# A change to a kernel

A Trainium2 kernel in raw Bass. Each change is traced through the code before it is run; then its result is given, and at the end why.

## The inputs

From the reference program:

~~~python
kernel_name = 'mk_vit_tower_cls_d1_tok_img768_r4_0d3323'
~~~

The reference program's inputs, by name, type and shape:

~~~text
x: float32 [16, 128, 128, 3]
cls_tok: float32 [1, 1, 192]
L0_tok_W: float32 [768, 192]
L0_tok_b: float32 [192]
L0_attn_w_qkv: float32 [192, 768]
L0_attn_temp: float32 [12, 1]
L0_attn_w_out: float32 [768, 192]
L0_attn_b_out: float32 [192]
L0_ffn_ln1_g: float32 [192]
L0_ffn_ln1_b: float32 [192]
L0_ffn_W1: float32 [768, 192]
L0_ffn_b1: float32 [768]
L0_ffn_ln2_g: float32 [768]
L0_ffn_ln2_b: float32 [768]
L0_ffn_W2: float32 [192, 768]
L0_ffn_b2: float32 [192]
L0_ffn_sparsity: float32 []
~~~

## The kernel

This version passes the check below. Parts that the changes do not touch are left out, as marked.

~~~python
from contextlib import ExitStack
import numpy as np
import concourse.bass as bass
from concourse import mybir
from concourse.alu_op_type import AluOpType as ALU
ACT = mybir.ActivationFunctionType
AX = mybir.AxisListType
F32 = mybir.dt.float32
BF16 = mybir.dt.bfloat16
I32 = mybir.dt.int32
F16 = mybir.dt.float16
U16 = mybir.dt.uint16
P = 128
# ... lines 14 to 16 left out
D = 192
HALF = D // 2
HID = 768
C = HID // P
HEADS = 12
IPT = P // PATCHES
TILES = BATCH // IPT
EPS = 1e-5
N_W = HID * D
WCOLS = N_W // P
HI_ROUNDS = 15
LO_ROUNDS = 16
ROUNDS = HI_ROUNDS + LO_ROUNDS
FOLD = SEQ // 2
BIG = 3.0e38
ROUND_MAGIC = 1.5 * 2.0 ** 23
# ... lines 33 to 41 stand in the diff
def head_row(h):
    c = h // 2
    return 32 * (c % 4) + 2 * (c // 4) + h % 2
def vit_block(nc, x_t, cls_tok, tok_w, rows3, w_qkv, temp_cols, w_out, ln1_gb, w1_flat, w1_t, b1,
              ln2_gb, w2_t, sparsity, head_cols, rows_ident, out):
    ctx = ExitStack()
    with ctx:
        def sb(name, shape, dt=F32):
            return ctx.enter_context(nc.sbuf_tensor(name, shape, dt))
        def pb(name, shape, dt=F32):
            return ctx.enter_context(nc.psum_tensor(name, shape, dt))
        def sem(name):
            return ctx.enter_context(nc.semaphore(name))
        x_sb = sb("x_sb", [P, TILES, C, P])
        tokw_sb = sb("tokw_sb", [P, C, D])
        rows3_sb = sb("rows3_sb", [P, 3, D])
        tokb_sb, bout_sb, b2_sb = (rows3_sb[:, i, :] for i in range(3))
        wqkv_sb = sb("wqkv_sb", [HALF, 2, HID])
        wout_sb = sb("wout_sb", [P, C, D])
# ... lines 61 to 68 left out
        ones = sb("ones", [P, P])
# ... lines 70 to 73 left out
        h0 = sb("h0", [P, TILES, D])
        h0c = sb("h0c", [BATCH, D])
        hn = sb("hn", [P, 2, D])
# ... lines 77 to 99 left out
        h1 = sb("h1", [P, TILES, D])
        h1c = sb("h1c", [BATCH, D])
        yn = sb("yn", [P, 2, D])
        ync = sb("ync", [BATCH, D])
# ... lines 104 to 107 left out
        w1q = sb("w1q", [HALF + 1, 2, HID])
        w1t_sb = sb("w1t_sb", [HALF, 2, HID])
# ... lines 110 to 117 stand in the diff
        crow = sb("crow", [P, D])
        gl = sb("gl", [P, 2, C, P + BATCH])
# ... lines 120 to 123 left out
        fin = sb("fin", [P, 2, D])
        w1f_sb = sb("w1f_sb", [P, WCOLS])
        w2f_sb = sb("w2f_sb", [P, C, D])
        w2f = w2f_sb[:, :, :].rearrange("p c n -> p (c n)")
        flat = [w1f_sb[:, :], w2f]
        absw = sb("absw", [P, 2, WCOLS])
        hi16 = sb("hi16", [P, 2, WCOLS], U16)
        lo16 = sb("lo16", [P, 2, WCOLS], U16)
        wide = sb("wide", [P, 2, WCOLS])
        cmask = sb("cmask", [P, 2, WCOLS], BF16)
        asum = sb("asum", [P, 2])
        part = sb("part", [P, 4], F16)
        signs = sb("signs", [P, WCOLS - ONES_COLS], BF16)
        cand_off = sb("cand_off", [P, 2])
        cand = sb("cand", [P, 2])
        turn = sb("turn", [P, 2])
        stepc = sb("stepc", [P, 1])
# ... lines 141 to 146 stand in the diff
        ps_w = pb("ps_w", [P, 2, 512])
        ps_b = pb("ps_b", [P, 2, 512])
        ps_l = pb("ps_l", [P, 512])
        ps_o = pb("ps_o", [P, 512])
        ps_t = pb("ps_t", [P, 512])
# ... lines 152 to 157 stand in the diff
        row_in = sem("row_in")
        flat_in = [sem("w1_flat_in"), sem("w2_flat_in")]
        q_in = sem("q_in")
        wqkv_in = sem("wqkv_in")
        attn_in = sem("attn_in")
        ffn_in = sem("ffn_in")
        memsets = sem("memsets")
        ones_set = sem("ones_set")
        tok_done = sem("tok_done")
        h0_ready = sem("h0_ready")
# ... lines 168 to 216 left out
        abs_done = sem("abs_done")
        halves_ready = sem("halves_ready")
        q_step = sem("q_step")
        cand_ready = sem("cand_ready")
        mask_ready = sem("mask_ready")
        part_done = sem("part_done")
        part_copied = sem("part_copied")
# ... lines 224 to 237 stand in the diff
        rows_done = sem("rows_done")
        rows_ready = sem("rows_ready")
        N_ATTN = 3
        N_FFN = 4
        CLS = TILES
# ... lines 243 to 250 stand in the diff
            return t, CLS_WITH if t == CLS else t, col, n, h1c[:] if t == CLS else h1[:, t, :]
        def last_job(t):
# ... lines 253 to 255 left out
        def stores_before(i, j):
            return sum(1 if t == CLS else IPT for t, _, _ in JOBS[i:j:2])
        @block.sync
        def _(sp):
            sp.dma_start(x_sb[:, 0], x_t[0]).then_inc(x_in[0], 16)
            sp.dma_start(flat[0], w1_flat).then_inc(flat_in[0], 16)
            sp.dma_start(h0c[:], cls_tok.partition_broadcast(BATCH)).then_inc(row_in, 16)
            sp.dma_start(rows3_sb[:], rows3.partition_broadcast(P)).then_inc(row_in, 16)
# ... lines 264 to 268 left out
            sp.dma_start(w1t_sb[:], w1_t).then_inc(ffn_in, 16)
            sp.dma_start(w1q[HALF:HALF + 1, 1, :], b1).then_inc(ffn_in, 16)
            sp.dma_start(ln1gb_sb[:], ln1_gb).then_inc(ffn_in, 16)
            sp.dma_start(ln2gb_sb[:], ln2_gb).then_inc(ffn_in, 16)
            for i, (t, _, n) in enumerate(JOBS):
# ... lines 274 to 280 left out
            for i in range(2):
                sp.wait_ge(stored[i], 16 * stores_before(i, NJ))
# ... lines 283 to 289 stand in the diff
            return ps_w if j % 2 == 0 else ps_b
        def contract_bank(j):
            return ps_t if j % 2 == 0 else ps_o
# ... lines 293 to 295 left out
        def _(pe):
            def count(r, both=False):
                pe.wait_ge(mask_ready, r + 1)
                for m in range(2):
                    chunks = MCH if both or m == 0 else ONES_CH
                    for k in range(chunks):
                        last = nc.tensor.matmul(cnt_part[:, m:m + 1], cmask[:, m, k * P:(k + 1) * P],
                                                twos_bf[:, 0:1], start=(k == 0), stop=(k == chunks - 1))
                last.then_inc(part_done, 1)
            def total(r, both=False):
                pe.wait_ge(part_copied, r + 1)
                if not both:
                    nc.tensor.matmul(cnt_all, ones_bf[:], half_n[:], start=True, stop=False)
                    nc.tensor.matmul(cnt_all, ones_bf[:], part[:, 0:2], start=False, stop=False)
                    last = nc.tensor.matmul(cnt_all, ones_bf[:], part[:, 2:4], start=False, stop=True)
                else:
                    last = nc.tensor.matmul(cnt_all, ones_bf[:], part[:, 0:4:3], start=True, stop=True)
                last.then_inc(count_done, 1)
            def embed(t, ks):
# ... lines 315 to 322 stand in the diff
                    last = nc.tensor.matmul(dst, x_sb[:, t, k, :], tokw_sb[:, k, :],
                                            start=(k == 0), stop=(k == C - 1))
                if ks[-1] == C - 1:
                    last.then_inc(tok_done, 1)
# ... lines 327 to 335 left out
            def project(t, cs):
                if cs[0] == 0:
                    pe.wait_ge(hT_ready, t + 2)
                    if t == 0:
                        pe.wait_ge(wqkv_in, 16)
                    else:
                        pe.wait_ge(w_copied, t)
                n = P + 1 if t == 0 else P
                at = t * P + (t > 0)
                for c in cs:
                    for k in range(2):
                        last = nc.tensor.matmul(ps_w[:, c // 3, (c % 3) * n:(c % 3 + 1) * n],
                                                wqkv_sb[:, k, c * P:(c + 1) * P], hT_all[:, k, at:at + n],
                                                start=(k == 0), stop=(k == 1))
                if cs[-1] == C - 1:
# ... lines 351 to 357 stand in the diff
                        j = 2 * (c % 3) + b
                        g = 32 * (c % 4)
                        last = nc.tensor.matmul(ps_l[g:g + 32, b * SEQ:(b + 1) * SEQ],
# ... lines 361 to 363 left out
            def spread(t, cs):
                if cs[0] == 0:
                    pe.wait_ge(pi_ready, t + 1)
                    if t == 0:
                        pe.wait_ge(h0_ready, TILES)
# ... lines 369 to 371 left out
                for c in cs:
                    last = nc.tensor.matmul(ps_b[:, c // 3, (c % 3) * 2 * (SEQ + 1):(c % 3 + 1) * 2 * (SEQ + 1)],
# ... lines 374 to 377 left out
            def combine(t, cs):
# ... lines 379 to 384 left out
                for c in cs:
                    last = nc.tensor.matmul(ps_o[:, 0:D], oT[:, t % 2, c, :], wout_sb[:, c, :],
# ... lines 387 to 389 left out
            def combine_cls():
                pe.wait_ge(ocls_ready, TILES)
                pe.wait_ge(h1_ready, TILES)
                for c in range(C):
                    last = nc.tensor.matmul(ps_o[0:BATCH, 0:D], ocls[:, c, :], wout_sb[:, c, :],
                                            start=(c == 0), stop=(c == C - 1))
                last.then_inc(out_done, 1)
            def beta_row():
                pe.wait_ge(tern_step, 4)
                pe.wait_ge(bet_ready, 1)
                for c in range(C):
                    nc.tensor.matmul(ps_t[:, 0:D], bet_b[:, c, :], w2q[:, c, :], start=(c == 0), stop=(c == C - 1))
            def column_sums():
                pe.wait_ge(w2g_ready, C)
                for c in range(C):
                    last = nc.tensor.matmul(ps_t[:, D:2 * D], ones[:], w2g[:, c, 0:D],
# ... lines 406 to 425 left out
            def hidden(t):
                n = width(t)
                pe.wait_ge(yT_ready, 2 * (t + 1))
                if t == 0:
                    pe.wait_ge(tern_step, 2)
# ... lines 431 to 441 left out
            def contract(i):
# ... lines 443 to 451 left out
                for c in range(C):
                    nc.tensor.matmul(dst[0:n, 0:D + 1], gl[:, ht % 2, c, at:at + n], w2g[:, c, :],
                                     start=(c == 0), stop=(c == C - 1))
                pe.wait_ge(gsum_ready, ht + 1)
                nc.tensor.matmul(dst[0:n, D + 1:D + 2], gsum[:, ht % 2, at:at + n], ones[:, 0:1],
                                 start=True, stop=True).then_inc(ffn_done, 1)
            pe.wait_ge(ones_set, 4)
# ... lines 459 to 507 stand in the diff
                if s >= 2:
                    combine(s - 2, range(2, 3))
# ... lines 510 to 527 stand in the diff
            combine(TILES - 2, range(C))
            turn_yn(1)
# ... lines 530 to 537 left out
            for t in range(1, TILES):
# ... lines 539 to 542 left out
                    contract(last_job(t) - 1)
                if t + 2 < TILES:
# ... lines 545 to 552 stand in the diff
            act.dma_start(hcols_sb[:], head_cols).then_inc(attn_in, 16)
            def signs_of(r):
                act.wait_ge(cand_ready, cands(r))
                if r == 0:
                    act.wait_ge(halves_ready, 2)
                keys = hi16 if r < HI_ROUNDS else lo16
                with nc.allow_low_precision(reason="whole numbers up to WCOLS are exact in float16"):
                    nc.scalar.activation(signs[:], keys[:, 1, ONES_COLS:], ACT.Sign, bias=cand[:, 1:2], scale=-1.0,
                                         accum_out=part[:, 1:2])
# ... lines 562 to 595 left out
            def exps(t):
                act.wait_ge(nmx_ready, t + 1)
                for b in range(IPT):
                    nc.scalar.activation(ex[:, b, :], ps_l[:, b * SEQ:(b + 1) * SEQ], ACT.Exp, bias=nmx[:, b:b + 1],
                                         accum_out=sm[:, b:b + 1]).then_inc(exp_done, 1)
            def scale_pi(t):
# ... lines 602 to 604 left out
                for b in range(IPT):
                    nc.scalar.activation(pi[:, b, 0:SEQ], ex[:, b, :], ACT.Copy, scale=rsm[:, b:b + 1],
                                         accum_out=sp[:, 0, b:b + 1]).then_inc(pi_scaled, 1)
# ... lines 608 to 619 left out
            def gamma_w2():
                act.wait_ge(gb_ready, 2)
                act.wait_ge(tern_step, 4)
                for c in range(C):
                    nc.scalar.activation(w2g[:, c, 0:D], w2q[:, c, :], ACT.Copy, scale=gb2_s[:, 0, c:c + 1])\
                        .then_inc(w2g_ready, 1)
            for r in range(EARLY):
                signs_of(r)
                copy_part(r)
            for t in range(TILES):
                r = EARLY + t
# ... lines 631 to 633 left out
                if t == PROJECT_0 + 1:
                    act.wait_ge(w_done, 1)
                    nc.scalar.copy(wcls[:], ps_w[:, :, 0:3 * (P + 1)].rearrange("p k (c n) -> p k c n", n=P + 1)
                                   [:, :, :, P]).then_inc(wcls_copied, 1)
# ... lines 638 to 671 stand in the diff
            gamma_w2()
            for t in range(1, TILES):
                gelu(t)
        @block.gpsimd
        def _(pool):
            def rstd_front(f):
# ... lines 678 to 682 left out
                nc.gpsimd.tensor_scalar(rs0[0:n, i, 0:1], mv0[0:n, i, 1:2], EPS, None, ALU.add).then_inc(rs0_step, 1)
# ... lines 684 to 686 left out
            def add_bias(f):
                pool.wait_ge(hn_ready, f + 1)
                if f == 0:
                    nc.gpsimd.tensor_tensor(h0c[:], h0c[:], bout_sb[0:BATCH, :], ALU.add).then_inc(bias_in_h0, 1)
                else:
                    nc.gpsimd.tensor_tensor(h0[:, f - 1, :], h0[:, f - 1, :], bout_sb, ALU.add)\
                        .then_inc(bias_in_h0, 1)
            def spread_cls():
                pool.wait_ge(wcls_copied, 1)
                for i in range(2):
                    for b in range(IPT):
# ... lines 698 to 700 left out
                        nc.gpsimd.tensor_tensor(
                            wsq[:, i, :, :, PATCHES].rearrange("p k (c b) -> p k c b", b=IPT)[:, :, :, b],
                            wcls[:], wcls[:], ALU.mult).then_inc(wcls_spread, 1)
            def dots(t):
# ... lines 705 to 707 left out
                nc.gpsimd.tensor_tensor(wwp[:], w_s[:, t % 2], wp[:, t % 2], ALU.mult).then_inc(wwp_ready, 1)
                pool.wait_ge(wwp_ready, t + 1)
                nc.gpsimd.tensor_tensor(wwp[:, :, :, 0:FOLD], wwp[:, :, :, 0:FOLD], wwp[:, :, :, SEQ - FOLD:SEQ],
                                        ALU.add).then_inc(wwp_folded, 1)
            def plus_one(t):
                pool.wait_ge(ds_ready, t + 1)
                pool.wait_ge(inv_sum_ready, t + 1)
                nc.gpsimd.tensor_tensor(att[:, 0, :], ds[:], inv_sum[:], ALU.mult).then_inc(att_step, 1)
                pool.wait_ge(att_step, 2 * t + 1)
                nc.gpsimd.tensor_scalar(att[:, 1, :], att[:, 0, :], -1.0, -1.0, ALU.mult, ALU.add)\
                    .then_inc(att_step, 1)
            def attend(t):
# ... lines 720 to 724 left out
                nc.gpsimd.tensor_tensor(dst, src[:, :, 0:PATCHES],
                                        att[:, 2, :].unsqueeze(2).to_broadcast([P, 12, PATCHES]), ALU.mult)\
                    .then_inc(oT_ready, 1)
                nc.gpsimd.tensor_tensor(ocls[:, :, IPT * t:IPT * (t + 1)],
                                        src[:, :, PATCHES].rearrange("p (c b) -> p c b", b=IPT),
                                        att[:, 2, :].rearrange("p (c b) -> p c b", b=IPT), ALU.mult)\
                    .then_inc(ocls_ready, 1)
            def rstd_mid(t):
                n = BATCH if t == CLS else P
                pool.wait_ge(st1_step, 2 * t + 2)
                nc.gpsimd.tensor_scalar(rs1[0:n, t, 0:1], mv1[0:n, t, 1:2], 1.0 + EPS, EPS * EPS, ALU.mult, ALU.add)\
# ... lines 736 to 739 left out
            def moments(i):
# ... lines 741 to 745 left out
                nc.gpsimd.tensor_tensor(ms[0:n, b, 0:1], mom[0:n, b, 0:1], mom[0:n, b, 0:1], ALU.mult)\
                    .then_inc(ms_step, 1)
                pool.wait_ge(ms_step, 5 * i + 1)
                nc.gpsimd.tensor_tensor(ms[0:n, b, 1:2], mom[0:n, b, 1:2], ms[0:n, b, 0:1], ALU.subtract)\
                    .then_inc(ms_step, 1)
                pool.wait_ge(ms_step, 5 * i + 2)
                nc.gpsimd.tensor_scalar(ms[0:n, b, 0:1], ms[0:n, b, 1:2], 0.0, EPS, ALU.max, ALU.add)\
# ... lines 753 to 757 left out
                nc.gpsimd.tensor_tensor(ms[0:n, b, 3:4], mom[0:n, b, 0:1], ms[0:n, b, 2:3], ALU.mult)\
                    .then_inc(ms_step, 1)
            def add_crow(i):
# ... lines 761 to 766 left out
                nc.gpsimd.tensor_tensor(h, h, crow[0:n, :], ALU.add).then_inc(crow_in_h1, 1)
            nc.gpsimd.memset(neg_half[:], -0.5).then_inc(memsets, 1)
            nc.gpsimd.memset(w2g[:, :, D:D + 1], 1.0).then_inc(memsets, 1)
            pool.wait_ge(memsets, 3)
            pool.wait_ge(row_in, 32)
            rstd_front(0)
            add_bias(0)
# ... lines 774 to 779 stand in the diff
                if t >= 2:
                    rstd_mid(t - 2)
                dots(t)
                if t == LAST_ROUNDS:
# ... lines 784 to 795 left out
        def _(dve):
            nc.vector.memset(ones[:], 1.0).then_inc(ones_set, 1)
# ... lines 798 to 800 left out
            nc.vector.memset(half_n[:, 1:2], float(WCOLS - ONES_COLS)).then_inc(ones_set, 1)
# ... lines 802 to 805 left out
            nc.vector.memset(cand_off[:, 1:2], 0.0)
            def first_cands(rounds):
# ... lines 808 to 813 stand in the diff
                nc.vector.tensor_scalar(hi16[:, m, :], v[:, :, 1], 0x7FFF, None, ALU.bitwise_and)\
                    .then_inc(halves_ready, 1)
            def masks(r):
                dve.wait_ge(cand_ready, cands(r))
                keys = hi16 if r < HI_ROUNDS else lo16
                if r == 0:
                    dve.wait_ge(halves_ready, 2)
                nc.vector.tensor_scalar(cmask[:, 0, :], keys[:, 0, :], cand[:, 0:1], None, ALU.is_lt)
                nc.vector.tensor_scalar(cmask[:, 1, 0:ONES_COLS], keys[:, 1, 0:ONES_COLS], cand[:, 1:2], None,
                                        ALU.is_lt).then_inc(mask_ready, 1)
            def turn_of(r):
                dve.wait_ge(count_done, r + 1)
                nc.vector.tensor_scalar(turn[:], cnt_all, col(8), 0.5, ALU.is_le, ALU.subtract)\
                    .then_inc(turn_step, 1)
            def next_cand(r):
                dve.wait_ge(turn_step, r + 1)
                dve.wait_ge(step_halved, r + 1)
                nc.vector.scalar_tensor_tensor(cand[:], turn[:], stepc[:], cand[:], ALU.mult, ALU.add)\
                    .then_inc(cand_ready, 1)
            def halve(r):
                if r != HI_ROUNDS - 1:
                    nc.vector.tensor_scalar(stepc[:], stepc[:], 0.5, None, ALU.mult).then_inc(step_halved, 1)
# ... lines 836 to 854 stand in the diff
                if r == HI_ROUNDS - 1:
                    low_keys()
# ... lines 857 to 883 stand in the diff
                    dve.wait_ge(h0_ready, f)
                nc.vector.bn_stats(st0[0:n, f % 2, :], h0c[:] if f == 0 else h0[:, f - 1, :]).then_inc(st0_step, 1)
# ... lines 886 to 889 left out
            def take_tok(t):
                dve.wait_ge(tok_done, t + 1)
                src = embed_bank(t)[:, 0:D]
                nc.vector.tensor_tensor(h0[:, t, :], src, tokb_sb, ALU.add).then_inc(h0_ready, 1)
            def norm_front(f):
                n = BATCH if f == 0 else P
                i = f % 2
                src = h0c[:] if f == 0 else h0[:, f - 1, :]
                dve.wait_ge(rs0_step, 2 * f + 2)
                if f >= 2:
                    dve.wait_ge(hn_turned, f - 1)
                nc.vector.tensor_scalar(hn[0:n, i, :], src, mv0[0:n, i, 0:1], rs0[0:n, i, 1:2],
                                        ALU.subtract, ALU.mult).then_inc(hn_ready, 1)
            def temp_cols_in():
                dve.wait_ge(attn_in, 16 * N_ATTN)
                nc.vector.tensor_tensor(tcols[:], hcols_sb[:], temp_sb[:], ALU.mult).then_inc(tcols_ready, 1)
            def norms(t):
                dve.wait_ge(wsq_ready, t + 1)
                if t == 0:
                    dve.wait_ge(wcls_spread, 4 * IPT)
                nc.vector.tensor_reduce(n2[:], wsq[:, t % 2].rearrange("p k j n -> p (k j) n"), AX.X, ALU.add)\
                    .then_inc(norm_step, 1)
            def guard_norms(t):
                dve.wait_ge(norm_step, 3 * t + 1)
                nc.vector.tensor_scalar(inv[:, 0, :], n2[:], 1e-24, None, ALU.max).then_inc(norm_step, 1)
            def invert_norms(t):
                dve.wait_ge(norm_step, 3 * t + 2)
                nc.vector.reciprocal(inv[:, 1, :], inv[:, 0, :]).then_inc(norm_step, 1)
            def place_norms(t):
                dve.wait_ge(norm_step, 3 * t + 3)
                if t == 0:
                    dve.wait_ge(tcols_ready, 1)
                if t >= 1:
                    dve.wait_ge(logits_done, t)
                nc.vector.tensor_tensor(invm[:, :, :].rearrange("p (c b) h -> p c b h", b=IPT),
                                        tcols[:, :, :].unsqueeze(2).to_broadcast([P, C, IPT, 32]),
                                        inv[:, 1, :].rearrange("p (c b) -> p c b", b=IPT).unsqueeze(3)
                                        .to_broadcast([P, C, IPT, 32]), ALU.mult).then_inc(invm_ready, 1)
            def row_max(t):
                dve.wait_ge(logits_done, t + 1)
                nc.vector.tensor_reduce(nmx[:], ps_l[:, 0:IPT * SEQ].rearrange("p (b n) -> p b n", n=SEQ),
# ... lines 931 to 934 left out
            def sum_guard(t):
                dve.wait_ge(pi_scaled, 2 * (t + 1))
                nc.vector.tensor_scalar(sp[:, 1, :], sp[:, 0, :], 1e-8, None, ALU.add).then_inc(sp_ready, 1)
# ... lines 938 to 940 left out
            def spread_view():
                return ps_b[:, :, 0:6 * (SEQ + 1)].rearrange("p k (j n) -> p k j n", n=SEQ + 1)
            def weigh(t):
# ... lines 944 to 947 left out
                nc.vector.tensor_tensor(wp[:, t % 2], w_s[:, t % 2], spread_view()[:, :, :, 0:SEQ], ALU.mult)\
# ... lines 949 to 953 left out
            def sum_dots(t):
# ... lines 955 to 957 left out
                nc.vector.tensor_reduce(ds[:], wwp[:, :, :, 0:SEQ - FOLD].rearrange("p k j n -> p (k j) n"),
                                        AX.X, ALU.add).then_inc(ds_ready, 1)
# ... lines 960 to 964 left out
            def take_out(t):
# ... lines 966 to 969 left out
                nc.vector.tensor_tensor(h1[:, t, :] if t < TILES else h1c[:], ps_o[0:n, 0:D], src, ALU.add)\
# ... lines 971 to 981 left out
            def sel_op(ins):
                done[0] += 1
                ins.then_inc(sel_step2, 1)
                dve.wait_ge(sel_step2, done[0])
            def lower_statistic():
                dve.wait_ge(cand_ready, ROUNDS + 2)
                sel_op(nc.vector.tensor_tensor(bits[:, 0, :], cand[:], cand_off[:], ALU.subtract))
                sel_op(nc.vector.tensor_copy(bits[:, 1, :], hi_f[:]))
                sel_op(nc.vector.tensor_scalar(bits[:, 2, :], bits[:, 1, :], 16, None, ALU.logical_shift_left))
                sel_op(nc.vector.tensor_tensor(bits[:, 3, :], bits[:, 2, :], bits[:, 0, :], ALU.bitwise_or))
                dve.wait_ge(abs_done, 2)
                for m in range(2):
                    last = nc.vector.tensor_scalar(cmask[:, m, :], absw[:, m, :], s_lo[:, m:m + 1], None, ALU.is_le)
                last.then_inc(mask_ready, 1)
            def next_statistic():
                for m in range(2):
                    sel_op(nc.vector.tensor_scalar(wide[:, m, :], absw[:, m, :], s_lo[:, m:m + 1], BIG,
                                                   ALU.is_le, ALU.mult))
                for m in range(2):
                    nc.vector.tensor_tensor_reduce(out=wide[:, m, :], in0=wide[:, m, :], in1=absw[:, m, :],
                                                   scale=1.0, scalar=BIG, op0=ALU.add, op1=ALU.min,
                                                   accum_out=sel[:, 0, m:m + 1]).then_inc(sel_step2, 1)
                    done[0] += 1
                dve.wait_ge(sel_step2, done[0])
                nc.vector.tensor_scalar(sel[:, 1, :], sel[:, 0, :], -1.0, None, ALU.mult).then_inc(next_ready, 1)
            def thresholds():
                dve.wait_ge(count_done, ROUNDS + 1)
                sel_op(nc.vector.tensor_scalar(sel[:, 5, :], cnt_all, 0.5, None, ALU.mult))
                nc.vector.tensor_scalar(sel[:, 3, :], sel[:, 5, :], col(5), None, ALU.is_gt).then_inc(sel_step, 1)
                dve.wait_ge(sel_step, 1)
                sel_op(nc.vector.tensor_tensor(sel[:, 4, :], sel[:, 3, :], s_lo, ALU.mult))
                sel_op(nc.vector.tensor_scalar(sel[:, 5, :], sel[:, 3, :], 1.0, None, ALU.subtract))
                dve.wait_ge(next_all, 1)
                sel_op(nc.vector.tensor_tensor(sel[:, 6, :], sel[:, 5, :], sel[:, 2, :], ALU.mult))
                sel_op(nc.vector.tensor_tensor(sel[:, 7, :], sel[:, 4, :], sel[:, 6, :], ALU.add))
                sel_op(nc.vector.tensor_scalar(sel[:, 8, :], s_lo, col(6), None, ALU.mult))
# ... lines 1018 to 1025 stand in the diff
                return sel[0:n, 11, m:m + 1]
            def ternary_1():
                dve.wait_ge(ffn_in, 16 * N_FFN)
                nc.vector.tensor_scalar(w1neg[:], w1t_sb[:], below(0, HALF), None, ALU.is_lt).then_inc(tern_step, 1)
                dve.wait_ge(tern_step, 1)
# ... lines 1031 to 1041 stand in the diff
            def spread_beta():
                dve.wait_ge(gb_ready, 2)
                nc.vector.tensor_copy(bet_b[:], gb2_s[:, 1, :].unsqueeze(2).to_broadcast([P, C, P]))\
                    .then_inc(bet_ready, 1)
            def common_rows():
                dve.wait_ge(rows_done, 1)
                nc.vector.tensor_tensor(crow[:], ps_t[:, 0:D], b2_sb, ALU.add).then_inc(rows_ready, 1)
                nc.vector.tensor_scalar(cg[:], ps_t[:, D:2 * D], -1.0, None, ALU.mult).then_inc(rows_ready, 1)
            def norm_mid(t):
# ... lines 1051 to 1054 left out
                nc.vector.tensor_scalar(dst, src, mv1[0:n, t, 0:1], rs1[0:n, t, 1:2], ALU.subtract, ALU.mult)\
                    .then_inc(ync_ready if t == CLS else yn_ready, 1)
            def take_yT(t):
# ... lines 1058 to 1061 left out
                for k in range(2):
                    nc.vector.tensor_scalar(yT[0:HALF, t % 2, k, 0:n],
                                            ffn_turn_bank(t)[0:HALF, 128 + k * n:128 + (k + 1) * n],
                                            gb1_s[:, 0, k:k + 1], gb1_s[:, 1, k:k + 1], ALU.mult, ALU.add)\
                        .then_inc(yT_ready, 1)
            def sum_squares(t):
# ... lines 1068 to 1071 left out
                nc.vector.tensor_reduce(gsum[:, t % 2, 0:n], glsq[:, t % 2, :, 0:n].rearrange("p c n -> p n c"),
                                        AX.X, ALU.add).then_inc(gsum_ready, 1)
            def take_moments(i):
# ... lines 1075 to 1078 left out
                nc.vector.tensor_scalar(mom[0:n, i % 2, :], contract_bank(i)[0:n, D:D + 2], 1.0 / HID, None, ALU.mult)\
                    .then_inc(mom_ready, 1)
            def finish(i):
# ... lines 1082 to 1087 left out
                nc.vector.scalar_tensor_tensor(fin[0:n, b, :], cg[0:n, :], ms[0:n, b, 3:4], h, ALU.mult, ALU.add)\
                    .then_inc(fin_step, 1)
# ... lines 1090 to 1146 stand in the diff
                    lower_statistic()
                if ahead:
# ... lines 1149 to 1165 stand in the diff
                    stats_mid(s - 2)
                    aggr_mid(s - 2)
# ... lines 1168 to 1180 stand in the diff
            sum_dots(TILES - 1)
            norm_mid(2)
# ... lines 1183 to 1205 left out
def kernel(x, cls_tok, L0_tok_W, L0_tok_b, L0_attn_w_qkv, L0_attn_temp, L0_attn_w_out, L0_attn_b_out, L0_ffn_ln1_g,
# ... lines 1207 to 1221 left out
    ins = {
        "x_t": img.transpose(2, 1, 0, 3),
        "cls_tok": np.asarray(cls_tok).reshape(D),
# ... lines 1225 to 1230 left out
        "w1_flat": np.asarray(L0_ffn_W1).reshape(P, WCOLS),
# ... lines 1232 to 1235 left out
        "sparsity": np.asarray(L0_ffn_sparsity).reshape(1),
# ... lines 1237 to 1241 left out
    for name, a in ins.items():
# ... lines 1243 to 1245 left out
    out = nc.dram_tensor("out_0", (BATCH, SEQ, D), F32, kind="ExternalOutput").ap()
# ... lines 1247 to 1249 left out
~~~

## The check

Each version is built for the chip and then run in the instruction-level simulator with its race detector on. The run must end, and the outputs must be finite and agree with the reference within bounds. A version can fail by a data race, a semaphore race, a deadlock, NaN or inf, wrong values, a read of memory that it has not written, or a refusal by the build. The simulator fills memory that was never written with NaN and refuses most reads of bytes that still belong to an earlier tile.

## Change 1, to the kernel above

~~~diff
--- before.py
+++ after.py
@@ -33,9 +33,9 @@
 MCH = WCOLS // P
 ONES_CH = 4
 ONES_COLS = ONES_CH * P
-EARLY = 1
-ATTN_PLAN = [4, 4, 4, 4, 4, 2]
-assert EARLY + TILES + sum(ATTN_PLAN) == ROUNDS
+EARLY = 2
+ATTN_PLAN = [(0, 1, 2, 3), (0, 2, 3), (0, 1, 2, 3), (0, 1, 2, 3), (0, 1, 2, 3), (0, 1)]
+assert EARLY + TILES + sum(map(len, ATTN_PLAN)) == ROUNDS
 LAST_ROUNDS = len(ATTN_PLAN) - 1
 PROJECT_0 = 3
 CLS_WITH = 3
@@ -110,8 +110,9 @@
         w1neg = sb("w1neg", [HALF, 2, HID])
         gb1_s = sb("gb1_s", [HALF, 2, 2])
         gb2_s = sb("gb2_s", [P, 2, C])
-        w2q = sb("w2q", [P, C, D])
-        w2neg = sb("w2neg", [P, C, D])
+        w2_work = sb("w2_work", [P, 2, WCOLS])
+        hi_value = w2_work[:, :, :]
+        w2q, w2neg = (w2_work[:, i, :].rearrange("p (c n) -> p c n", n=D) for i in range(2))
         w2g = sb("w2g", [P, C, D + 1])
         bet_b = sb("bet_b", [P, C, P])
         cg = sb("cg", [P, D])
@@ -141,6 +142,7 @@
         q_sb = sb("q_sb", [P, 1])
         qs = sb("qs", [P, 12])
         hi_f = sb("hi_f", [P, 2])
+        hi_top = sb("hi_top", [P, 2])
         bits = sb("bits", [P, 4, 2], I32)
         sel = sb("sel", [P, 12, 2])
         w_scale = sb("w_scale", [P, 2])
@@ -152,6 +154,7 @@
         ps_c = pb("ps_c", [P, 512])
         cnt_part = ps_c[:, 0:2]
         cnt_all = ps_c[:, 4:6]
+        asum_all = ps_c[:, 8:10]
         x_in = [sem(f"x_in{t}") for t in range(TILES)]
         tokw_in = sem("tokw_in")
         consts_in = sem("consts_in")
@@ -224,14 +227,15 @@
         count_done = sem("count_done")
         turn_step = sem("turn_step")
         step_halved = sem("step_halved")
+        hi_value_ready = sem("hi_value_ready")
         low_step = sem("low_step")
         sel_step = sem("sel_step")
         sel_step2 = sem("sel_step2")
         next_ready = sem("next_ready")
         next_all = sem("next_all")
-        asum_done = sem("asum_done")
         thresh_ready = sem("thresh_ready")
         tern_step = sem("tern_step")
+        scale_ready = sem("scale_ready")
         gb_ready = sem("gb_ready")
         w2g_ready = sem("w2g_ready")
         bet_ready = sem("bet_ready")
@@ -243,8 +247,9 @@
         JOBS = [(t, 0, P) for t in range(TILES)]
         JOBS.insert(CLS_WITH + 1, (CLS, P, BATCH))
         NJ = len(JOBS)
-        rounds_of = {s: [EARLY + TILES + sum(ATTN_PLAN[:s]) + i for i in range(k)]
-                     for s, k in enumerate(ATTN_PLAN)}
+        starts = [EARLY + TILES + sum(map(len, ATTN_PLAN[:i])) for i in range(len(ATTN_PLAN))]
+        rounds_of = {i: {place: starts[i] + k for k, place in enumerate(places)}
+                     for i, places in enumerate(ATTN_PLAN)}
         block = ctx.enter_context(nc.Block())
         def job(i):
             t, col, n = JOBS[i]
@@ -283,7 +288,7 @@
         def turn_bank(f):
             return ps_t if f % 2 == 0 else ps_b[:, 0, :]
         def embed_bank(t):
-            return ps_o if t % 2 == 0 else ps_b[:, 1, :]
+            return (ps_o, ps_b[:, 1, :], ps_l)[t % 3]
         def ffn_turn_bank(j):
             return ps_c if j % 2 == 0 else ps_l
         def hidden_bank(j):
@@ -315,8 +320,8 @@
                 if ks[0] == 0:
                     if t == 0:
                         pe.wait_ge(tokw_in, 16)
-                    if t >= 2:
-                        pe.wait_ge(h0_ready, t - 1)
+                    if t >= 3:
+                        pe.wait_ge(h0_ready, t - 2)
                     pe.wait_ge(x_in[t], 16)
                 dst = embed_bank(t)[:, 0:D]
                 for k in ks:
@@ -351,7 +356,9 @@
                     last.then_inc(w_done, 1)
             def logits(t):
                 pe.wait_ge(invm_ready, t + 1)
-                if t >= 1:
+                if t == 0:
+                    pe.wait_ge(h0_ready, TILES - 2)
+                else:
                     pe.wait_ge(exp_done, 2 * t)
                 for b in range(IPT):
                     for c in range(C):
@@ -459,49 +466,46 @@
             embed(0, range(C))
             for r in range(EARLY):
                 count(r)
-                embed(1, range(0, 3))
+                embed(1, range(3 * r, 3 * r + 3))
                 total(r)
             pe.wait_ge(consts_in, 16)
             for t in range(TILES):
-                r = EARLY + t
-                if t + 1 < TILES:
-                    embed(t + 1, range(3 if t == 0 else 0, 4))
-                if t == PROJECT_0:
-                    project(0, range(0, 3))
-                count(r)
+                if t + 2 < TILES:
+                    embed(t + 2, range(C))
+                if t == PROJECT_0 or t == TILES - 2:
+                    project(0 if t == PROJECT_0 else 1, range(0, 3))
+                count(EARLY + t)
                 turn_hn(t)
-                if t + 1 < TILES:
-                    embed(t + 1, range(4, C))
                 if t == PROJECT_0:
                     project(0, range(3, C))
-                total(r)
-                if t == TILES - 1:
+                total(EARLY + t)
+                if t == TILES - 2:
                     logits(0)
             turn_hn(TILES)
             for s in range(TILES):
-                rr = rounds_of.get(s, [])
+                rr = rounds_of.get(s, {})
                 ahead = s + 1 < TILES
-                if ahead:
+                if 1 <= s < TILES - 1:
                     project(s + 1, range(0, 3))
-                if s == LAST_ROUNDS + 1:
+                if s == 1:
                     pe.wait_ge(abs_done, 2)
-                    pe.wait_ge(sel_step, 1)
-                    nc.tensor.matmul(cnt_all, ones[:], asum[:], start=True, stop=True).then_inc(asum_done, 1)
-                if len(rr) > 0:
+                    pe.wait_ge(mask_ready, rr[0] + 1)
+                    nc.tensor.matmul(asum_all, ones[:], asum[:], start=True, stop=True)
+                if 0 in rr:
                     count(rr[0])
                 if ahead:
                     project(s + 1, range(3, 4))
-                if len(rr) > 0:
+                if 0 in rr:
                     total(rr[0])
                 if ahead:
                     project(s + 1, range(4, C))
                 if s >= 2:
                     combine(s - 2, range(0, 1))
-                if len(rr) > 1:
+                if 1 in rr:
                     count(rr[1])
                 if s >= 2:
                     combine(s - 2, range(1, 2))
-                if len(rr) > 1:
+                if 1 in rr:
                     total(rr[1])
                 if s == LAST_ROUNDS:
                     count(ROUNDS, both=True)
@@ -510,18 +514,18 @@
                 if s == LAST_ROUNDS:
                     total(ROUNDS, both=True)
                 spread(s, range(0, 4))
-                if len(rr) > 2:
+                if 2 in rr:
                     count(rr[2])
                 spread(s, range(4, C))
-                if len(rr) > 2:
+                if 2 in rr:
                     total(rr[2])
                 if s >= 2:
                     combine(s - 2, range(3, C))
-                if len(rr) > 3:
+                if 3 in rr:
                     count(rr[3])
                 if ahead:
                     logits(s + 1)
-                if len(rr) > 3:
+                if 3 in rr:
                     total(rr[3])
             turn_yn(0)
             hidden(0)
@@ -545,8 +549,8 @@
                     hidden(t + 2)
         @block.scalar
         def _(act):
+            act.dma_start(q_sb[:], sparsity.partition_broadcast(P)).then_inc(q_in, 16)
             act.dma_start(tokw_sb[:], tok_w).then_inc(tokw_in, 16)
-            act.dma_start(q_sb[:], sparsity.partition_broadcast(P)).then_inc(q_in, 16)
             act.dma_start(w2f_sb[:], w2_t).then_inc(flat_in[1], 16)
             act.dma_start(ri_sb[:], rows_ident).then_inc(consts_in, 16)
             act.dma_start(temp_sb[:], temp_cols.partition_broadcast(P)).then_inc(attn_in, 16)
@@ -638,34 +642,34 @@
                     square_w(0)
                 if t == PROJECT_0 + 2:
                     copy_w(0)
+                if t in (2, 3):
+                    m = t - 2
+                    nc.scalar.activation(absw[:, m, :], flat[m], ACT.Abs, accum_out=asum[:, m:m + 1])\
+                        .then_inc(abs_done, 1)
             for s in range(TILES):
-                rr = rounds_of.get(s, [])
+                rr = rounds_of.get(s, {})
                 ahead = s + 1 < TILES
-                if len(rr) > 0:
+                if 0 in rr:
                     signs_of(rr[0])
                 if s == 0:
                     copy_hT(TILES)
                 exps(s)
-                if len(rr) > 0:
+                if 0 in rr:
                     copy_part(rr[0])
                 scale_pi(s)
-                if len(rr) > 1:
+                if 1 in rr:
                     signs_of(rr[1])
                     copy_part(rr[1])
                 if ahead:
                     square_w(s + 1)
                 if s == LAST_ROUNDS:
                     copy_part(ROUNDS)
-                if len(rr) > 2:
+                if 2 in rr:
                     signs_of(rr[2])
                     copy_part(rr[2])
                 if ahead:
                     copy_w(s + 1)
-                if s == 0:
-                    for m in range(2):
-                        nc.scalar.activation(absw[:, m, :], flat[m], ACT.Abs, accum_out=asum[:, m:m + 1])\
-                            .then_inc(abs_done, 1)
-                if len(rr) > 3:
+                if 3 in rr:
                     signs_of(rr[3])
                     copy_part(rr[3])
             gelu(0)
@@ -774,6 +778,10 @@
             for t in range(TILES):
                 rstd_front(t + 1)
                 add_bias(t + 1)
+                if t in (1, 2):
+                    pool.wait_ge(halves_ready, 2)
+                    nc.gpsimd.tensor_scalar(hi_value[:, t - 1, :], hi16[:, t - 1, :], 65536.0, None, ALU.mult)\
+                        .then_inc(hi_value_ready, 1)
                 if t == PROJECT_0 + 1:
                     spread_cls()
             for t in range(TILES):
@@ -808,6 +816,26 @@
                 nc.vector.memset(cand[:, 0:1], 2.0 ** (rounds - 1))
                 nc.vector.memset(cand[:, 1:2], 2.0 ** (rounds - 1) - 0.5).then_inc(cand_ready, 1)
             first_cands(HI_ROUNDS)
+            dve.wait_ge(q_in, 16)
+            steps = [0]
+            def q_op(ins):
+                steps[0] += 1
+                ins.then_inc(q_step, 1)
+                dve.wait_ge(q_step, steps[0])
+            def col(i):
+                return qs[:, i:i + 1]
+            q_op(nc.vector.tensor_scalar(col(0), q_sb[:], float(N_W - 1), None, ALU.mult))
+            q_op(nc.vector.tensor_scalar(col(1), col(0), ROUND_MAGIC, None, ALU.add))
+            q_op(nc.vector.tensor_scalar(col(1), col(1), ROUND_MAGIC, None, ALU.subtract))
+            q_op(nc.vector.tensor_tensor(col(2), col(1), col(0), ALU.is_gt))
+            q_op(nc.vector.tensor_tensor(col(2), col(1), col(2), ALU.subtract))
+            q_op(nc.vector.tensor_scalar(col(4), col(2), 0.0, float(N_W - 1), ALU.max, ALU.min))
+            q_op(nc.vector.tensor_scalar(col(8), col(4), 2.0, None, ALU.mult))
+            q_op(nc.vector.tensor_tensor(col(3), col(0), col(2), ALU.subtract))
+            q_op(nc.vector.tensor_scalar(col(6), col(3), -1.0, 1.0, ALU.mult, ALU.add))
+            q_op(nc.vector.tensor_scalar(col(7), col(3), 0.0, None, ALU.is_gt))
+            q_op(nc.vector.tensor_tensor(col(7), col(2), col(7), ALU.add))
+            q_op(nc.vector.tensor_scalar(col(5), col(7), 0.0, float(N_W - 1), ALU.max, ALU.min))
             for m in range(2):
                 dve.wait_ge(flat_in[m], 16)
                 v = flat[m].bitcast(U16).rearrange("p (n e) -> p n e", e=2)
@@ -836,19 +864,19 @@
             def low_keys():
                 nc.vector.tensor_tensor(hi_f[:], cand[:], cand_off[:], ALU.subtract).then_inc(low_step, 1)
                 dve.wait_ge(low_step, 1)
-                for m in range(2):
-                    nc.vector.tensor_scalar(wide[:, m, :], hi16[:, m, :], hi_f[:, m:m + 1], 65536.0,
-                                            ALU.subtract, ALU.mult).then_inc(low_step, 1)
+                nc.vector.tensor_scalar(hi_top[:], hi_f[:], 65536.0, None, ALU.mult).then_inc(low_step, 1)
+                dve.wait_ge(low_step, 2)
+                dve.wait_ge(hi_value_ready, 2)
                 for m in range(2):
                     v = flat[m].bitcast(U16).rearrange("p (n e) -> p n e", e=2)
-                    dve.wait_ge(low_step, 2 + m)
-                    nc.vector.tensor_tensor(wide[:, m, :], wide[:, m, :], v[:, :, 0], ALU.add).then_inc(low_step, 1)
+                    nc.vector.scalar_tensor_tensor(wide[:, m, :], hi_value[:, m, :], hi_top[:, m:m + 1], v[:, :, 0],
+                                                   ALU.subtract, ALU.add).then_inc(low_step, 1)
                 for m in range(2):
-                    dve.wait_ge(low_step, 4 + m)
+                    dve.wait_ge(low_step, 3 + m)
                     nc.vector.tensor_scalar(lo16[:, m, :], wide[:, m, :], 0.0, 65535.0, ALU.max, ALU.min)\
                         .then_inc(low_step, 1)
                 nc.vector.memset(stepc[:], 2.0 ** (LO_ROUNDS - 1)).then_inc(step_halved, 1)
-                dve.wait_ge(low_step, 7)
+                dve.wait_ge(low_step, 6)
                 first_cands(LO_ROUNDS)
             def next_masks(r):
                 dve.wait_ge(cand_ready, cands(r) + 1)
@@ -857,27 +885,6 @@
                 if r + 1 < ROUNDS:
                     masks(r + 1)
                 halve(r)
-            masks(0)
-            dve.wait_ge(q_in, 16)
-            steps = [0]
-            def q_op(ins):
-                steps[0] += 1
-                ins.then_inc(q_step, 1)
-                dve.wait_ge(q_step, steps[0])
-            def col(i):
-                return qs[:, i:i + 1]
-            q_op(nc.vector.tensor_scalar(col(0), q_sb[:], float(N_W - 1), None, ALU.mult))
-            q_op(nc.vector.tensor_scalar(col(1), col(0), ROUND_MAGIC, None, ALU.add))
-            q_op(nc.vector.tensor_scalar(col(1), col(1), ROUND_MAGIC, None, ALU.subtract))
-            q_op(nc.vector.tensor_tensor(col(2), col(1), col(0), ALU.is_gt))
-            q_op(nc.vector.tensor_tensor(col(2), col(1), col(2), ALU.subtract))
-            q_op(nc.vector.tensor_scalar(col(4), col(2), 0.0, float(N_W - 1), ALU.max, ALU.min))
-            q_op(nc.vector.tensor_scalar(col(8), col(4), 2.0, None, ALU.mult))
-            q_op(nc.vector.tensor_tensor(col(3), col(0), col(2), ALU.subtract))
-            q_op(nc.vector.tensor_scalar(col(6), col(3), -1.0, 1.0, ALU.mult, ALU.add))
-            q_op(nc.vector.tensor_scalar(col(7), col(3), 0.0, None, ALU.is_gt))
-            q_op(nc.vector.tensor_tensor(col(7), col(2), col(7), ALU.add))
-            q_op(nc.vector.tensor_scalar(col(5), col(7), 0.0, float(N_W - 1), ALU.max, ALU.min))
             def stats_front(f):
                 n = BATCH if f == 0 else P
                 if f >= 1:
@@ -1018,8 +1025,6 @@
                 sel_op(nc.vector.tensor_scalar(sel[:, 9, :], sel[:, 7, :], col(3), None, ALU.mult))
                 sel_op(nc.vector.tensor_tensor(sel[:, 10, :], sel[:, 8, :], sel[:, 9, :], ALU.add))
                 sel_op(nc.vector.tensor_scalar(sel[:, 11, :], sel[:, 10, :], -1.0, None, ALU.mult))
-                dve.wait_ge(asum_done, 1)
-                sel_op(nc.vector.tensor_scalar(w_scale[:], cnt_all, 1.0 / N_W, None, ALU.mult))
             def above(m, n=P):
                 return sel[0:n, 10, m:m + 1]
             def below(m, n=P):
@@ -1031,11 +1036,13 @@
                 nc.vector.scalar_tensor_tensor(w1q[0:HALF], w1t_sb[:], above(0, HALF), w1neg[:],
                                                ALU.is_gt, ALU.subtract).then_inc(tern_step, 1)
             def ternary_2():
-                nc.vector.tensor_scalar(w2neg[:], w2f_sb[:], below(1), None, ALU.is_lt).then_inc(tern_step, 1)
+                nc.vector.tensor_scalar(w2neg, w2f_sb[:], below(1), None, ALU.is_lt).then_inc(tern_step, 1)
                 dve.wait_ge(tern_step, 3)
-                nc.vector.scalar_tensor_tensor(w2q[:], w2f_sb[:], above(1), w2neg[:],
+                nc.vector.scalar_tensor_tensor(w2q, w2f_sb[:], above(1), w2neg,
                                                ALU.is_gt, ALU.subtract).then_inc(tern_step, 1)
             def scale_gb():
+                dve.wait_ge(scale_ready, 1)
+                dve.wait_ge(ffn_in, 16 * N_FFN)
                 nc.vector.tensor_scalar(gb1_s[:], ln1gb_sb[:], w_scale[0:HALF, 0:1], None, ALU.mult)\
                     .then_inc(gb_ready, 1)
                 nc.vector.tensor_scalar(gb2_s[:], ln2gb_sb[:], w_scale[:, 1:2], None, ALU.mult).then_inc(gb_ready, 1)
@@ -1090,57 +1097,59 @@
                 dve.wait_ge(fin_step, 2 * i + 1)
                 nc.vector.scalar_tensor_tensor(fin[0:n, b, :], contract_bank(i)[0:n, 0:D], ms[0:n, b, 2:3],
                                                fin[0:n, b, :], ALU.mult, ALU.add).then_inc(fin_step, 1)
+            masks(0)
             dve.wait_ge(row_in, 32)
             stats_front(0)
             aggr_front(0)
             for r in range(EARLY):
                 turn_of(r)
-                norm_front(0)
                 next_cand(r)
                 next_masks(r)
+                if r == 0:
+                    norm_front(0)
             for t in range(TILES):
                 take_tok(t)
+                if t == PROJECT_0 + 3:
+                    norms(0)
                 turn_of(EARLY + t)
                 stats_front(t + 1)
+                if t == PROJECT_0 + 3:
+                    guard_norms(0)
                 next_cand(EARLY + t)
+                if t == PROJECT_0 + 3:
+                    invert_norms(0)
+                    place_norms(0)
                 aggr_front(t + 1)
                 next_masks(EARLY + t)
                 norm_front(t + 1)
                 if t == PROJECT_0 + 1:
                     temp_cols_in()
-                if t == PROJECT_0 + 2:
-                    norms(0)
-                    guard_norms(0)
-                if t == PROJECT_0 + 3:
-                    invert_norms(0)
-                    place_norms(0)
             for s in range(TILES):
-                rr = rounds_of.get(s, [])
-                before = rounds_of.get(s - 1, [])
+                rr = rounds_of.get(s, {})
+                before = rounds_of.get(s - 1, {})
                 ahead = s + 1 < TILES
-                if len(before) > 3:
+                if 3 in before:
                     turn_of(before[3])
                     next_cand(before[3])
                 row_max(s)
-                if len(before) > 3:
+                if 3 in before:
                     next_masks(before[3])
                 soft_scale(s)
-                if s == LAST_ROUNDS + 1:
-                    thresholds()
-                    ternary_1()
-                if len(rr) > 0:
+                if 0 in rr:
                     turn_of(rr[0])
+                if s == 1:
+                    nc.vector.tensor_scalar(w_scale[:], asum_all, 1.0 / N_W, None, ALU.mult).then_inc(scale_ready, 1)
                 sum_guard(s)
-                if len(rr) > 0:
+                if 0 in rr:
                     next_cand(rr[0])
                 invert_sum(s)
-                if len(rr) > 0:
+                if 0 in rr:
                     next_masks(rr[0])
-                if len(rr) > 1:
+                if 1 in rr:
                     turn_of(rr[1])
                 if s >= 1:
                     sum_dots(s - 1)
-                if len(rr) > 1:
+                if 1 in rr:
                     next_cand(rr[1])
                     next_masks(rr[1])
                 if s == LAST_ROUNDS:
@@ -1149,17 +1158,19 @@
                     norms(s + 1)
                 if s >= 1:
                     invert_att(s - 1)
-                if len(rr) > 2:
+                if 2 in rr:
                     turn_of(rr[2])
                 if ahead:
                     guard_norms(s + 1)
-                if len(rr) > 2:
+                if 2 in rr:
                     next_cand(rr[2])
                 if ahead:
                     invert_norms(s + 1)
                     place_norms(s + 1)
-                if len(rr) > 2:
+                if 2 in rr:
                     next_masks(rr[2])
+                if s == LAST_ROUNDS + 1:
+                    thresholds()
                 weigh(s)
                 if s >= 2:
                     take_out(s - 2)
@@ -1168,13 +1179,14 @@
                 if s == LAST_ROUNDS:
                     next_statistic()
                 if s == LAST_ROUNDS + 1:
+                    ternary_1()
                     scale_gb()
-                    ternary_2()
                     norm_mid(0)
-            spread_beta()
             take_yT(0)
             norm_mid(1)
             take_yT(1)
+            ternary_2()
+            spread_beta()
             take_out(TILES - 2)
             stats_mid(TILES - 2)
             aggr_mid(TILES - 2)
~~~

### Trace

1. Hunks in order.
- Constants: `EARLY` 1→2; `ATTN_PLAN` becomes tuples of places.
- SBUF: `w2q`, `w2neg` become views of `w2_work`, aliased as `hi_value`; new `hi_top`.
- PSUM: new `asum_all = ps_c[:, 8:10]`.
- Semaphores: `hi_value_ready`, `scale_ready` added, `asum_done` removed.
- `rounds_of` becomes place→round.
- `embed_bank` rotates over `ps_o`, `ps_b[:,1]`, `ps_l`; `embed` waits `h0_ready >= t-2`.
- `logits(0)` waits `h0_ready >= TILES-2`.
- PE schedule: embed two ahead, `project(1, 0..2)` and `logits(0)` at `t == TILES-2`, asum matmul at `s == 1`.
- ACT: DMA swap; Abs moved to `t in (2, 3)`.
- Pool: `hi_value` written from `hi16`.
- DVE: `q_op` chain moved up, `low_keys` rewritten, `w_scale` moved, `scale_gb` waits, norms, `thresholds`, ternaries moved.

2. Round numbers. Old assert: 1+TILES+22=31, so TILES=8. New: 2+8+21=31, it holds. Starts: 10, 14, 17, 21, 25, 29. For s=1: {0:14, 2:15, 3:16}. Round 14 is `HI_ROUNDS-1`, so `low_keys` runs at s=1, place 0.

3. Embed banks. Tiles 0,3,6 use `ps_o`; 1,4,7 `ps_b[:,1]`; 2,5 `ps_l`. `embed(3)` waits `h0_ready>=1` (`take_tok(0)` read `ps_o`); `embed(7)` waits 5 (`take_tok(4)`). `logits(0)` waits 6, which is `take_tok(5)`, the last reader of `ps_l`. `spread(0)` waits `h0_ready>=TILES`. `embed(1)` runs k=0..2, then 3..5; the `count`/`total` between them write another bank, `ps_c`. Each reuse has its wait.

4. Wait cycles in the t loop. PE at t: `embed(t+2)` needs `h0_ready>=t` (`take_tok(t-1)`), which DVE issues before `turn_of` of that trip. At t=6 DVE does `take_tok(6)`, then `norms(0)`, needing `wsq_ready>=1` (`square_w(0)` at ACT t=4) and `wcls_spread` (Pool t=4), both earlier. `logits(0)` follows `total(8)` and needs `place_norms(0)`, which follows `turn_of(8)`, `next_cand(8)`. No cycle. `project(1, 0..2)` at PE t=6 waits `hT_ready>=3` and `w_copied>=1` (ACT t=5), both issued in earlier trips. Its groups close per c, and `project(1, 3..5)` at s=0 writes the other `ps_w` bank and increments `w_done`. The bodies of `copy_hT`, `copy_w`, `square_w` are left out.

5. Is `ps_w` bank 0 free at t=6? Readers of tile 0 are the `wcls` copy, `square_w(0)` and `copy_w(0)`, all on ACT, the last incrementing `w_copied`; the earlier wait `pe.wait_ge(w_copied, t)` is the same one, only reached sooner. Closed by that line.

6. Abs on ACT at t=2,3 reads `flat[m]`. Is the DMA ordered? `signs_of(0)` has `act.wait_ge(halves_ready, 2)`, and those increments follow `dve.wait_ge(flat_in[m], 16)`. `asum` is read by PE after `pe.wait_ge(abs_done, 2)`; `lower_statistic` keeps its own wait. Ordered.

7. `hi_value`. Pool waits `halves_ready>=2`, reads U16 `hi16` and writes fp32 SBUF, no PSUM operand. `low_keys` waits `hi_value_ready>=2`. `w2neg` (row 1) and `w2q` (row 0) overwrite it much later on DVE, after `dve.wait_ge(low_step, 3 + m)` covered the reads. WCOLS=1152=C·D, the view fits. `low_step`: 1 `hi_f`, 2 `hi_top`, 3,4 `wide`, 5,6 `lo16`; the waits 2, 3+m, 6 match. hi·65536 and the difference are exact in fp32; inexact sums only arise far outside the clamp. Space: `w2_work` equals the two tensors it replaces.

8. `q_op` moved ahead of the halves; `col(8)` is still written before `turn_of(0)`. `masks(0)` now precedes `dve.wait_ge(row_in, 32)` and keeps its waits.

9. The asum matmul into `ps_c` at s=1, after `pe.wait_ge(mask_ready, 15)`. `masks(14)` comes from `next_masks(13)`, after `turn_of(13)`, and `next_cand(13)` waited `turn_step>=14`; so DVE's read of `cnt_all` is complete. `total(13)` waited `part_copied>=14`, so ACT's read of `cnt_part` is complete. `start=True` clears bank bits with no group open; `count(14)` and `total(14)` start their own. By the Trainium skill, "PSUM — Partial Sum Buffer", `first_mm` clears bits, not data, so columns 8:10 survive. The same page says matmuls complete in program order, so `count_done>=15` covers the asum write.

10. The read: `tensor_scalar(w_scale[:], asum_all, ...)` directly after `turn_of(14)`. The write is ordered by `dve.wait_ge(count_done, 15)`. Who next touches bank `ps_c`? ACT's `copy_part(14)` finished before `total(14)`. PE's next write is `count(15)`, waiting `mask_ready>=16`, incremented by `masks(15)` on DVE. Between them: `next_cand(14)` waits `turn_step`, which names `turn_of` only, not the `w_scale` op; `scale_ready` is waited only in `scale_gb` at s=6. So the edge from this read to `count(15)` is: DVE queue order, then the completion of a much later DVE instruction. The PSUM page states VectorE's queue is strict FIFO; on completion order of DVE instructions the Trainium skill does not say it outright. `turn_of`'s own read has an explicit self-wait; this one has none. `count(15)` writes columns 0:2 and `total(15)` 4:6, not 8:10, so no byte overlaps; only a bank conflict is in question. Many self-waited DVE instructions (`low_step` 1 to 6) lie between, each started after this read was dispatched to the same datapath. Real overlap in time is not plausible; formally it stays a possible report.

11. Later writers of columns 8:10: `ffn_turn_bank(0)` is `ps_c`, read at columns 128 onward; `turn_yn` lines are left out. `scale_gb` waits `scale_ready` at s=6 before `norm_mid(0)`, which orders the read ahead of them.

12. Removed block: `dve.wait_ge(asum_done, 1)` and PE's `pe.wait_ge(sel_step, 1)`. These guarded `cnt_all` reuse by the asum matmul, which no longer writes it. After `total(ROUNDS)`, `thresholds` reads `cnt_all` at s=6; the next `ps_c` write is `turn_yn(0)`, behind `norm_mid(0)`, behind `sel_op` self-waits. `mask_ready` count: 31 masks plus `lower_statistic` = 32, as `count(ROUNDS)` expects.

13. Ternaries. Order remains `ternary_1` (1,2), `ternary_2` (3,4). Does anything before `ternary_2` need `tern_step>=4`? PE: `turn_yn(0)`, `hidden(0)` (needs 2), `combine(6)`, `turn_yn(1)`; `take_yT(1)` needs `turn_yn(1)`. `beta_row` position is left out, past line 529, after `turn_yn(1)`. `combine(6)` waits are left out; DVE did `take_out(5)` at s=7. ACT: `gelu(0)` then `gamma_w2`. `spread_beta` follows `scale_gb`. No cycle in the printed lines.

14. s=1 without place 1: PE, ACT and DVE all skip it; `count(15)` follows `spread(1, 0..3)`, DVE's `next_masks(14)` precedes `sum_dots(0)`, `turn_of(15)`; rounds stay in ascending order on each engine.

15. Weighing. No certain fault was found. The riskiest new access is the `asum_all` read in bank `ps_c`: its write is closed by `dve.wait_ge(count_done, r + 1)`, and the following PE write touches other bytes behind `mask_ready>=16`. A possible bank-conflict report ranks first among failures, then unseen waits. The forecast is a pass.

Verdict before the run: it passes the check (chance of passing: 66 in 100).

### Result

The version passed the check.

## Why change 1 passed

A near version failed with a data race:

~~~text
PsumBankConflict: PSUM bank conflict (core 0): Activation READ(ps_c) and the earlier PE WRITE(ps_c) both use PSUM bank 7, partitions 0-31, and nothing orders them: the earlier instruction is PE instruction #366 and engine Activation is only synchronized with PE instructions through #363.
Prior Instruction I-539 :  PE Matmult wait:S[abs_done]>=2 out=[dt.float32@ps_c_set+8:[[512, 128], [1, 2]]] in=[dt.float32@asum_set:[[2, 128], [1, 2]], dt.float32@ones_set:[[128, 128], [1, 128]]] start_tensor_calc=True stop_tensor_calc=True tile_size=(128, 128) tile_position=(0, 0) 
[cut]
~~~

From that version to this one:

~~~diff
--- before.py
+++ after.py
@@ -488,11 +488,12 @@
                 if 1 <= s < TILES - 1:
                     project(s + 1, range(0, 3))
+                if s == 1:
+                    pe.wait_ge(abs_done, 2)
+                    pe.wait_ge(mask_ready, rr[0] + 1)
+                    nc.tensor.matmul(asum_all, ones[:], asum[:], start=True, stop=True)
                 if 0 in rr:
                     count(rr[0])
                 if ahead:
                     project(s + 1, range(3, 4))
-                if s == 1:
-                    pe.wait_ge(abs_done, 2)
-                    nc.tensor.matmul(asum_all, ones[:], asum[:], start=True, stop=True)
                 if 0 in rr:
                     total(rr[0])
~~~

The new matmul into `asum_all` shares the `ps_c` bank with `cnt_part` and `cnt_all`. The rule is in the Trainium skill, "PSUM — Partial Sum Buffer": two engines on one bank and quadrant must be ordered by semaphore, even on disjoint columns.

In the near version the matmul stood between `count(rr[0])` and `total(rr[0])`, waiting only on `abs_done`. `count` puts `part_done` on its last matmul, so an ACT read released by that increment has no edge to a later PE write. The message fits: the prior instruction writes `ps_c_set+8`, is PE instruction #366, and Activation is synchronized only through #363. The reader is likely `copy_part(14)`, whose body is left out.

Here the matmul is issued before `count(14)`, and matmuls complete in program order, so `part_done` and `count_done` cover it. `pe.wait_ge(mask_ready, rr[0] + 1)`, value 15, guards the other side: `masks(14)` follows `next_cand(13)`, which waited `turn_step` for the read of `cnt_all` in `turn_of(13)`. The move without that wait is not run. ACT's round 13 read is behind `part_copied` in `total(13)`. On a chip the near version risks `PSUM_COLLISION`; the simulator pass settles nothing there.

The trace in hindsight. The forecast was right. Step 9 examined the deciding access and closed DVE's and ACT's earlier reads of `ps_c`. It left implicit the edge the near version broke: `part_done` of `count(14)` ordering ACT's read after the asum matmul.

Step 10's doubt, the `w_scale` read against `count(15)`, drew no report in this run; for the chip it is not run. Steps 4, 5, 11, 12 and 13 rested on left-out lines (`copy_w`, `square_w`, `turn_yn`, `beta_row` placement, `combine` waits), and steps 9 and 10 on `copy_part` incrementing `part_copied`; the run shows no deadlock or race there.

To carry over. When a matmul is added into spare columns of a PSUM bank that other engines read, one way is to place it, with no group open in the bank, before the matmul that carries the readers' semaphore increment, and behind a wait that covers the bank's previous reads. Disjoint columns do not separate the accesses.
